# A change to a kernel

A Trainium2 kernel in raw Bass. Each change is traced through the code before it is run; then its result is given, and at the end why.

## The inputs

The reference program's inputs, by name, type and shape:

~~~text
x: float32 [8, 256, 512]
ctx_2048: float32 [8, 256, 512]
mask_BxS2_bk0: bool [8, 256]
L0_xattn_q_w: float32 [512, 512]
L0_xattn_q_b: float32 [512]
L0_xattn_k_w: float32 [512, 512]
L0_xattn_k_b: float32 [512]
L0_xattn_v_w: float32 [512, 512]
L0_xattn_v_b: float32 [512]
L0_xattn_k_img_w: float32 [512, 512]
L0_xattn_k_img_b: float32 [512]
L0_xattn_v_img_w: float32 [512, 512]
L0_xattn_v_img_b: float32 [512]
L0_xattn_o_w: float32 [512, 512]
L0_xattn_o_b: float32 [512]
L0_xattn_norm_q_w: float32 [512]
L0_xattn_norm_k_w: float32 [512]
L0_xattn_norm_k_img_w: float32 [512]
L0_ffn_gate_weight: float32 [64, 512]
L0_ffn_w_gate: float32 [64, 512, 192]
L0_ffn_w_up: float32 [64, 512, 192]
L0_ffn_w_down: float32 [64, 192, 512]
L1_ffn_gate_w: float32 [1408, 512]
L1_ffn_up_w: float32 [1408, 512]
L1_ffn_down_w: float32 [512, 1408]
L1_ffn_gate_s: float32 [1408]
L1_ffn_up_s: float32 [1408]
L1_ffn_down_s: float32 [512]
~~~

## The kernel

This version passes the check below. Parts that the changes do not touch are left out, as marked.

~~~python
from contextlib import ExitStack
import numpy as np
import concourse.bass as bass
from concourse import mybir
F32 = mybir.dt.float32
F32R = mybir.dt.float32r
F16 = mybir.dt.float16
I32 = mybir.dt.int32
U32 = mybir.dt.uint32
U8 = mybir.dt.uint8
ALU = mybir.AluOpType
ACT = mybir.ActivationFunctionType
AX = mybir.AxisListType
P = 128
B, S, D = 8, 256, 512
T = B * S
NT = T // P
TPB = S // P
DC = D // P
NH, HD = 16, 32
HG = P // HD
E, K, I = 64, 8, 192
NBLK = T * K // P + E
GB = 4
NTAB = NBLK + 2 * GB
IB = I - P
NWB = 3
WORDS, WORDS_AT = 3, (1, 9, 17, 25)
F, FC = 1408, 1408 // P
# ... lines 30 to 32 left out
class Steps:
    def __init__(self, nc, ctx, name, names, lag=4):
        self.sem, self.names, self.lag, self.at = ctx.enter_context(nc.semaphore(name)), names, lag, 0
    def start(self, eng):
        eng.sem_inc(self.sem, self.lag * len(self.names))
    def done(self, ins, name):
        assert self.names[self.at] == name, (self.names[self.at], name)
        self.at = (self.at + 1) % len(self.names)
        ins.then_inc(self.sem, 1)
    def value(self, unit, name):
        return (unit + self.lag) * len(self.names) + self.names.index(name) + 1
    def wait(self, eng, unit, name):
        eng.wait_ge(self.sem, self.value(unit, name))
def apart(eng, sem):
    eng.sem_inc(sem, 1)
class Chain:
    def __init__(self, nc, ctx, name, eng=None):
        self.sem, self.n, self.eng = ctx.enter_context(nc.semaphore(name)), 0, eng
# ... lines 51 to 54 left out
def project(nc, x_in, xT_in, ctxT_in, wT_in, rows_in, X, qT, kT, V, ident, scratch, spare_row):
# ... lines 56 to 58 left out
    with ExitStack() as ctx:
        sb = lambda name, shape, dt=F32: ctx.enter_context(nc.sbuf_tensor(name, shape, dt))
        ps = lambda name, shape, dt=F32: ctx.enter_context(nc.psum_tensor(name, shape, dt))
        sem = lambda name: ctx.enter_context(nc.semaphore(name))
        with ExitStack() as arriving:
            raw_w, raw_c, raw_x = [arriving.enter_context(nc.sbuf_tensor(f"raw_{n}", [P, k, DC, w], F32)) for n, k, w in (("w", 3, D), ("c", CBUF, P), ("x", 1, P))]
# ... lines 65 to 77 left out
        s_rows, s_o, s_id, s_mean_w, s_eps, s_apart = sem("p_rows"), sem("p_o"), sem("p_id"), sem("p_mean_w"), sem("p_eps"), sem("p_apart")
        s_high, s_low, s_mean, s_centred, s_qw = sem("p_w_high"), sem("p_w_low"), sem("p_mean"), sem("p_centred"), sem("p_qw")
        peK, peV, peQ = [Steps(nc, ctx, "p_pe" + n, [n]) for n in "kvq"]
        peKT, peQT = [Steps(nc, ctx, "p_pe" + n, [n]) for n in ("kT", "qT")]
        dveC, dveX, dveV = Steps(nc, ctx, "p_dveC", ["low"]), Steps(nc, ctx, "p_dveX", ["low"]), Steps(nc, ctx, "p_dveV", ["vb"])
        dveK, dveQ = Steps(nc, ctx, "p_dveK", ["kb", "kr"]), Steps(nc, ctx, "p_dveQ", ["qb", "qr", "qn"])
        dveS = Steps(nc, ctx, "p_dveS", ["stats", "mv"])
        actC, actX = Steps(nc, ctx, "p_actC", ["high"]), Steps(nc, ctx, "p_actX", ["high"])
        actK, actQ = Steps(nc, ctx, "p_actK", ["sq", "sd", "kn"]), Steps(nc, ctx, "p_actQ", ["sq", "sd"])
        actKT, actQT = Steps(nc, ctx, "p_actKT", ["kT"]), Steps(nc, ctx, "p_actQT", ["qT"])
        poolR = Steps(nc, ctx, "p_poolR", ["var", "rstd"])
# ... lines 89 to 93 left out
        def _(eng):
# ... lines 95 to 132 left out
        def _(eng):
# ... lines 134 to 138 left out
            eng.wait_ge(s_id, 1)
            eng.affine_select(out=ident[:, :], in_=ident[:, :], compare_op=ALU.not_equal, fill=1.0, base=0,
                              pattern=[[-1, P]], channel_multiplier=1).then_inc(s_id, 1)
            eng.wait_ge(s_eps, 2)
            eng.wait_ge(s_o, 16)
            for t in tiles:
                dveS.wait(eng, t, "mv")
                poolR.done(eng.tensor_scalar_add(rstd[:, t:t + 1], mv[:, t % 2, 1:2], LN_EPS), "var")
                poolR.wait(eng, t, "var")
# ... lines 148 to 150 left out
        def _(eng):
            for x in (peK, peV, peQ, peKT, peQT):
                x.start(eng)
            def products(psum, high, low, w, first, ready):
                for c in range(DC):
                    if first:
                        eng.wait_ge(s_low, ORDER.index(w) * DC + c + 1)
# ... lines 158 to 163 left out
            def k(t):
                actC.wait(eng, t, "high")
                actK.wait(eng, t - 1, "kn")
                peK.done(products(pk, ch[:, t % CBUF, :, :], cl[:, t % CBUF, :, :], 1, t == 0, lambda: dveC.wait(eng, t, "low")), "k")
            def v(t):
                dveV.wait(eng, t - 1, "vb")
                peV.done(products(pv, ch[:, t % CBUF, :, :], cl[:, t % CBUF, :, :], 2, t == 0, lambda: None), "v")
            def q(t):
                actX.wait(eng, t, "high")
                dveQ.wait(eng, t - 2, "qn")
                peQ.done(products(pq[t % 2], x_at(t, xh, ch), x_at(t, xl, cl), 0, t == 0, lambda: dveX.wait(eng, t, "low")), "q")
            def turn_k(t):
                actK.wait(eng, t, "kn")
                actKT.wait(eng, t - 1, "kT")
# ... lines 178 to 180 left out
            def turn_q(t):
                dveQ.wait(eng, t, "qn")
                actQT.wait(eng, t - 1, "qT")
# ... lines 184 to 186 left out
            def mean():
                eng.wait_ge(s_mean_w, 1)
# ... lines 189 to 191 left out
                m.then_inc(s_mean, 1)
                eng.wait_ge(s_id, 2)
# ... lines 194 to 214 left out
        def _(eng):
            for x in (actC, actX, actK, actQ, actKT, actQT):
                x.start(eng)
            eng.wait_ge(s_eps, 2)
# ... lines 219 to 225 left out
            def weights(w, ready):
                for c in range(DC):
                    ready(c)
                    eng.activation(Wh[:, w, c, :], raw_w[:, w, c, :], ACT.Copy).then_inc(s_high, 1)
# ... lines 230 to 240 left out
            def k_normed(t):
                deviation(actK, t, dveK, "kb", pk[:, :], kms)
                dveK.wait(eng, t, "kr")
                peKT.wait(eng, t - 1, "kT")
# ... lines 245 to 251 left out
            for s in range(NT - 1):
# ... lines 253 to 260 left out
                if s == 0:
                    weights(0, lambda c: eng.wait_ge(s_centred, c + 1))
# ... lines 263 to 279 left out
        def _(eng):
            for x in (dveC, dveX, dveV, dveK, dveQ, dveS):
                x.start(eng)
            def context(t):
                actC.wait(eng, t, "high")
                dveC.done(eng.tensor_tensor(cl[:, t % CBUF, :, :], raw_c[:, t % CBUF, :, :], ch[:, t % CBUF, :, :].bitcast(F32), ALU.subtract), "low")
            def tokens(n):
                actX.wait(eng, n, "high")
                dveX.done(eng.tensor_tensor(x_at(n, xl, cl), x_at(n, raw_x, raw_c), x_at(n, xh, ch).bitcast(F32), ALU.subtract), "low")
            def weights(w):
                for c in range(DC):
                    eng.wait_ge(s_high, ORDER.index(w) * DC + c + 1)
                    eng.tensor_tensor(Wl[:, w, c, :], raw_w[:, w, c, :], Wh[:, w, c, :].bitcast(F32), ALU.subtract).then_inc(s_low, 1)
            def centred():
                eng.wait_ge(s_mean, 1)
                for c in range(DC):
                    at = raw_w[:, 0, c, :]
                    eng.tensor_tensor(at, at, pq[1][:, :], ALU.subtract).then_inc(s_centred, 1)
            def k_bias(t):
                peK.wait(eng, t, "k")
                dveK.done(eng.tensor_tensor(pk[:, :], pk[:, :], k_row, ALU.add), "kb")
            def k_scale(t):
                actK.wait(eng, t, "sd")
                dveK.done(eng.reciprocal(krs[:, :], kms[:, 1:2]), "kr")
            def v_bias(t):
                peV.wait(eng, t, "v")
                dveV.done(eng.tensor_tensor(V[:, t, :], pv[:, :], v_row, ALU.add), "vb")
            def q_scaled(t):
                peQ.wait(eng, t, "q")
                poolR.wait(eng, tile[t], "rstd")
                dveQ.done(eng.scalar_tensor_tensor(pq[t % 2][:, :], pq[t % 2][:, :], rstd[:, tile[t]:tile[t] + 1], q_row, ALU.mult, ALU.add), "qb")
            def q_normed(t):
                actQ.wait(eng, t, "sd")
                dveQ.done(eng.reciprocal(qrs[:, :], qms[:, 1:2]), "qr")
                dveQ.wait(eng, t, "qr")
                peQT.wait(eng, t - 1, "qT")
                dveQ.done(eng.scalar_tensor_tensor(qn, pq[t % 2][:, :], qrs[:, 0:1], w_row, ALU.mult, ALU.mult), "qn")
            def moments(t):
# ... lines 318 to 320 left out
                dveS.wait(eng, t, "stats")
                poolR.wait(eng, t - 2, "var")
# ... lines 323 to 327 left out
            eng.wait_ge(s_rows, 32)
            for s in range(NT - 1):
# ... lines 330 to 337 left out
                if s == 0:
                    eng.scalar_tensor_tensor(w_row, qn, -HD ** -0.5, w_row, ALU.mult, ALU.mult).then_inc(s_qw, 1)
                if s == 1:
                    weights(0)
                    eng.wait_ge(s_qw, 1)
# ... lines 343 to 353 left out
            q_scaled(NT - 3)
            q_normed(NT - 3)
            k_bias(NT - 1)
            tokens(NT - 1)
            k_scale(NT - 1)
            q_scaled(NT - 2)
            q_normed(NT - 2)
# ... lines 361 to 367 stand in the diff
    SLOTS, BUFS, TURN = UNITS * PAIRS, 4, 3
    ACT_HEAD = 2
    slots = range(SLOTS + 5)
    with ExitStack() as ctx:
        sb = lambda name, shape, dt=F32: ctx.enter_context(nc.sbuf_tensor(name, shape, dt))
        ps = lambda name, shape, dt=F32: ctx.enter_context(nc.psum_tensor(name, shape, dt))
        low, tot, inv = [sb(n, [P, BUFS, PAIR, TPB]) for n in ("low", "tot", "inv")]
# ... lines 375 to 386 left out
        s_words = ctx.enter_context(nc.semaphore("a_words"))
        HIGHS, LOWS = range(8, 8 + DC), range(12, 12 + DC)
        s_wo, s_high = ctx.enter_context(nc.semaphore("a_wo")), ctx.enter_context(nc.semaphore("a_wo_high"))
        block = ctx.enter_context(nc.Block())
        @block.sync
        def _(eng):
# ... lines 393 to 402 left out
            eng.dma_start(ffn_d, a["ffn_dT"].rearrange("p f d -> p (f d)")).then_inc(s_words, 16)
            eng.wait_ge(s_rest, 16 * (NBLK - T * K // P))
# ... lines 405 to 411 left out
        def _(eng):
            for x in (peS, peT, peO):
                x.start(eng)
            def scores(s):
                u, x, b, g = place_of(s)
                actE.wait(eng, s - 2, "E")
                for h in range(TPB):
                    for i in range(PAIR):
                        rows = bass.ts(x * PAIR + i, HD)
                        m = eng.matmul(pS[s % 2][:, i, h, :], qT[rows, g, b * S + h * P:b * S + (h + 1) * P], kT[rows, g, bass.ts(b, S)],
                                       start=True, stop=True)
                peS.done(m, "S")
            def turn(s):
                u, x, b, g = place_of(s)
                for i in range(PAIR):
                    poolN.wait(eng, s, f"N{i}")
                    turned(eng, (s - 1) // PAIRS, (s - 1) % PAIRS * PAIR + i)
                    for kt in range(TPB):
                        for h in range(TPB):
                            m = eng.transpose(pT[i][:, kt, bass.ts(h, P)], prob[:, s % BUFS, i, h, bass.ts(kt, P)], ident[:, :])
                    peT.done(m, f"T{i}")
# ... lines 433 to 450 left out
        def _(eng):
            for x in (dveM, dveR, dveT):
                x.start(eng)
            for s in slots:
                if s < SLOTS:
                    peS.wait(eng, s, "S")
                    actE.wait(eng, s - BUFS, "E")
                    dveM.done(eng.tensor_reduce(low[:, s % BUFS, :, :], pS[s % 2][:, :, :, :], axis=AX.X, op=ALU.min), "M")
                r = s - 1
                if 0 <= r < SLOTS:
                    actE.wait(eng, r, "E")
# ... lines 462 to 473 left out
        def _(eng):
            for x in (actE, actT, actO):
                x.start(eng)
            for s in slots:
# ... lines 478 to 492 left out
                if s in HIGHS:
                    eng.wait_ge(s_wo, 16)
                    eng.activation(Wo[0][:, s - HIGHS[0], :], Wraw[:, s - HIGHS[0], :], ACT.Copy).then_inc(s_high, 1)
# ... lines 496 to 500 left out
        def _(eng):
            poolN.start(eng)
            eng.memset(zero[:, :], 0.0).then_inc(s_zero, 1)
            for s in range(SLOTS):
# ... lines 505 to 508 left out
                if s in LOWS:
                    c = s - LOWS[0]
                    eng.wait_ge(s_high, c + 1)
# ... lines 512 to 519 left out
def route(nc, a, h_dram, X, qT, Wo, L, mask16, cum16, m8, ident):
    tiles, HBUF = range(NT), 4
    THREE = ((0, 0), (0, 1), (1, 0))
    with ExitStack() as ctx:
        sb = lambda name, shape, dt=F32: ctx.enter_context(nc.sbuf_tensor(name, shape, dt))
        ps = lambda name, shape, dt=F32: ctx.enter_context(nc.psum_tensor(name, shape, dt))
        sem = lambda name: ctx.enter_context(nc.semaphore(name))
# ... lines 527 to 532 left out
        s_r, s_h, s_half, s_apart = sem("r_r"), [sem(f"r_h{i}") for i in range(HBUF)], sem("r_half"), sem("r_apart")
        peO, peH, peL = Steps(nc, ctx, "r_peO", ["o"]), Steps(nc, ctx, "r_peH", ["hT"]), Steps(nc, ctx, "r_peL", ["l"])
        dveO, dveX = Steps(nc, ctx, "r_dveO", ["oTl"]), Steps(nc, ctx, "r_dveX", ["x", "stats", "mv"])
        dveS = Steps(nc, ctx, "r_dveS", ["shift"])
        dveB = Steps(nc, ctx, "r_dveB", ["l", "top", "rest", "mask", "cum"])
# ... lines 538 to 541 left out
        def _(eng):
            eng.dma_start(Wr[:, :, :], a["router_wT"]).then_inc(s_r, 16)
            for t in tiles:
                actH.wait(eng, t, "h")
                eng.dma_start(h_dram[bass.ts(t, P), :], h[:, t % HBUF, :]).then_inc(s_h[t % HBUF], 16)
# ... lines 547 to 549 left out
        def _(eng):
# ... lines 551 to 553 left out
            for t in tiles:
                dveX.wait(eng, t, "mv")
# ... lines 556 to 560 left out
        def _(eng):
            for x in (peO, peH, peL):
                x.start(eng)
            def project_out(t):
                dveO.wait(eng, t, "oTl")
                dveX.wait(eng, t - 2, "x")
# ... lines 567 to 571 left out
            def turn(t):
                actH.wait(eng, t, "h")
                actT.wait(eng, t - 2, "hT")
                for c in range(DC):
                    m = eng.transpose(ph[t % 2][:, bass.ts(c, P)], h[:, t % HBUF, bass.ts(c, P)], ident[:, :])
                peH.done(m, "hT")
            def choose(t):
                actT.wait(eng, t, "hT")
                dveB.wait(eng, t - 2, "l")
# ... lines 581 to 593 left out
        def _(eng):
# ... lines 595 to 618 left out
        def _(eng):
# ... lines 620 to 674 left out
def place(nc, a, W, Wgu, ffn_gu, s_ffn, L, mask16, cum16, m8, slot8, w8, blk_tok, endb, blk_tab, tab_dram):
    ROUND = 1.5 * 2.0 ** 23
    with ExitStack() as ctx:
        sb = lambda name, shape, dt=F32: ctx.enter_context(nc.sbuf_tensor(name, shape, dt))
        ps = lambda name, shape, dt=F32: ctx.enter_context(nc.psum_tensor(name, shape, dt))
        sem = lambda name: ctx.enter_context(nc.semaphore(name))
        before, ones16 = sb("before", [P, P], F16), sb("ones16", [P, P], F16)
# ... lines 682 to 694 left out
        bits = [x[:, :, :].bitcast(I32) for x in found]
        prank, pcnt = [ps(f"prank{i}", [P, 512]) for i in range(2)], ps("pcnt", [P, E])
        prow, plist = ps("prow", [P, P]), ps("plist", [P, NTAB + 1])
        s_signs, s_iota, s_count, s_first, s_slot = sem("l_signs"), sem("l_iota"), sem("l_count"), sem("l_first"), sem("l_slot")
        s_row, s_step, s_sub, s_exp, s_mark = sem("l_row"), sem("l_step"), sem("l_sub"), sem("l_exp"), sem("l_mark")
        s_tab, s_tab2, s_apart = sem("l_tab"), sem("l_tab2"), sem("l_apart")
# ... lines 701 to 703 left out
        def _(eng):
# ... lines 705 to 708 left out
            eng.sem_inc(s_signs, 1)
# ... lines 710 to 718 left out
            eng.sem_inc(s_iota, 1)
# ... lines 720 to 723 left out
            eng.tensor_tensor(marked[:, :, :], mask16[:, :, :], order[:, :].unsqueeze(1).to_broadcast([P, NT, E]), ALU.mult).then_inc(s_mark, 1)
# ... lines 725 to 728 left out
        def _(eng):
# ... lines 730 to 747 left out
        def _(eng):
# ... lines 749 to 767 left out
        def _(eng):
            for n in range(NWB):
                W.load(eng, n, n, W.s_landing[n])
            eng.dma_start(Wgu[:, :, :, :].rearrange("p n c f -> p (n c f)").bitcast(F32), ffn_gu).then_inc(s_ffn, 16)
# ... lines 772 to 782 left out
            eng.dma_start(blk_tab[0:1, :], tab_dram.rearrange("(o b) v -> o (b v)", o=1)).then_inc(s_tab2, 16)
            eng.wait_ge(s_tab2, 48)
        @block.vector
        def _(eng):
# ... lines 787 to 789 left out
            eng.tensor_tensor(L[:, :, :], L[:, :, :], m8[:, :, 0:1].to_broadcast([P, NT, E]), ALU.subtract).then_inc(s_sub, 1)
# ... lines 791 to 808 left out
            eng.tensor_scalar(step[:, :, :], blk_f[:, :, :], -1.0, -0.5, ALU.mult, ALU.add).then_inc(s_step, 1)
# ... lines 810 to 821 left out
            eng.sem_inc(s_tab, 1)
# ... lines 823 to 832 left out
            words = L[:, :, :].bitcast(I32)
# ... lines 834 to 851 left out
class ExpertWeights:
    def __init__(self, nc, ctx, a):
        sb = lambda name, shape, dt=F32: ctx.enter_context(nc.sbuf_tensor(name, shape, dt))
        sem = lambda name: ctx.enter_context(nc.semaphore(name))
        self.a = a
        self.raw_gu, self.raw_d = sb("raw_gu", [P, NWB * DC, 2 * I]), sb("raw_d", [P, NWB * 2, D])
        self.gu = [sb(f"wgu_{h}", [P, NWB * DC, 2 * I], F32R) for h in ("high", "low")]
        self.d = [sb(f"wd_{h}", [P, NWB * 2, D], F32R) for h in ("high", "low")]
        self.s_landing = [sem(f"w_landing{u}") for u in range(NWB)] + [sem("w_landing")]
        self.s_raw, self.s_high_gu, self.s_high_d = sem("w_raw"), sem("w_high_gu"), sem("w_high_d")
        self.s_low_gu, self.s_low_d = sem("w_low_gu"), sem("w_low_d")
    def load(self, eng, n, buf, landing):
        eng.dma_start(self.raw_gu[:, bass.ds(buf * DC, DC), :], self.a["exp_gu"][n]).then_inc(landing, 16)
        eng.dma_start(self.raw_d[:, bass.ds(buf * 2, 2), :], self.a["exp_d"][n]).then_inc(landing, 16)
    def landed(self, eng, landing, loads):
        eng.wait_ge(landing, loads * 32)
        eng.sem_inc(self.s_raw, 1)
    def high_gu(self, eng, n, buf):
        eng.wait_ge(self.s_raw, n + 1)
        at = bass.ds(buf * DC, DC)
        eng.activation(self.gu[0][:, at, :], self.raw_gu[:, at, :], ACT.Copy).then_inc(self.s_high_gu, 1)
    def high_d(self, eng, n, buf):
        eng.wait_ge(self.s_raw, n + 1)
        at = bass.ds(buf * 2, 2)
        eng.activation(self.d[0][:, at, :], self.raw_d[:, at, :], ACT.Copy).then_inc(self.s_high_d, 1)
    def low_gu(self, eng, n, buf):
        eng.wait_ge(self.s_high_gu, n + 1)
        at = bass.ds(buf * DC, DC)
        eng.tensor_tensor(self.gu[1][:, at, :], self.raw_gu[:, at, :], self.gu[0][:, at, :].bitcast(F32), ALU.subtract).then_inc(self.s_low_gu, 1)
    def low_d(self, eng, n, buf):
        eng.wait_ge(self.s_high_d, n + 1)
        at = bass.ds(buf * 2, 2)
        eng.tensor_tensor(self.d[1][:, at, :], self.raw_d[:, at, :], self.d[0][:, at, :].bitcast(F32), ALU.subtract).then_inc(self.s_low_d, 1)
# ... lines 885 to 888 left out
    def ready_d(self, eng, n):
        eng.wait_ge(self.s_low_d, n + 1)
def used_groups(eng, endb):
    end = eng.value_load(endb[0:1, E - 1:E], min_val=T * K // P, max_val=NBLK)
    return eng.snap((end + GB - 1) // GB, min_val=T * K // P // GB, max_val=NBLK // GB)
def each_group(eng, begin, groups, one):
    least, four = T * K // P // GB, 4
# ... lines 896 to 898 left out
    with eng.Fori(0, (NBLK // GB - least) // four) as n:
        first = eng.snap(n * four + least, min_val=least, max_val=NBLK // GB - four)
        with eng.If(first < groups):
            with eng.Fori(0, four) as j:
                i = eng.snap(first + j, min_val=least, max_val=NBLK // GB - 1)
                with eng.If(i < groups):
                    one(i)
def norm_scales(nc, ctx, name, eng, link, mv, lnp, s_var, s_root):
    link(eng.tensor_scalar_add(mv[:, :, 1], mv[:, :, 1], LN_EPS))
    eng.sem_inc(s_var, 1)
# ... lines 909 to 915 stand in the diff
        sem = lambda name: ctx.enter_context(nc.semaphore(name))
        idx = [sb(f"idx{n}", [P, GB], U32) for n in range(2)]
        identr, s_identr = sb("identr", [P, P], F32R), sem("m_identr")
        hidTl = sb("hidTl", [P, 2, P], F32R)
        xg, xT = sb("xg", [P, GB, D], F32R), [sb(f"bxT{h}", [P, 2, DC, P], F32R) for h in "hl"]
        act_g, hid, hidTm, y = sb("act_g", [P, 2, I]), sb("hid", [P, 2, I]), sb("hidTm", [P, 2, 2, P], F32R), sb("y", [P, 2, D])
        px, pg, ph, py = [[ps(f"m_{n}{i}", [P, D]) for i in range(2)] for n in ("x", "g", "h", "y")]
        s_g, s_apart = [sem(f"m_g{u}") for u in range(GB)], sem("m_apart")
        s_y, s_clear = [sem(f"m_y{u}") for u in range(2)], sem("m_clear")
        held = spares[:, :, :].rearrange("p i (n d) -> p (i n) d", d=D)
        rounds = [range(WORDS * r, min(WORDS * (r + 1), FC)) for r in range(len(WORDS_AT))]
        s_words, dveD = [sem(f"m_words{r}") for r in range(len(rounds))], Steps(nc, ctx, "m_dveD", ["words"])
        peX, peG = Steps(nc, ctx, "m_peX", ["xT"]), Steps(nc, ctx, "m_peG", ["g"])
        peH, peY = Steps(nc, ctx, "m_peH", ["hT"]), Steps(nc, ctx, "m_peY", ["y"])
        dveX, dveH, dveT = Steps(nc, ctx, "m_dveX", ["xTl"]), Steps(nc, ctx, "m_dveH", ["h"]), Steps(nc, ctx, "m_dveT", ["hTc", "hTl"])
# ... lines 931 to 936 stand in the diff
        def entry(eng, b):
            e = eng.value_load(blk_tab[0:1, bass.ds((b + 2) * 2, 1)], min_val=0, max_val=E - 1)
            return e, eng.snap(e % NWB, min_val=0, max_val=NWB - 1)
        def begun(eng, b, most=E - NWB):
            return eng.value_load(blk_tab[0:1, bass.ds((b + 2) * 2 + 1, 1)], min_val=0, max_val=most)
        def split_next(eng, e, first, part):
            with eng.If(e > 0):
                n = e + (NWB - 1)
                peY.wait(eng, first - 1, "y")
                part(eng, n, n % NWB)
        @block.sync
        def _(eng):
            def one(b, u):
                e = begun(eng, b)
                actY.wait(eng, b, "y")
                eng.dma_start(y_dram[bass.ts(b, P), :], y[:, u % 2, :]).then_inc(s_y[u % 2], 16)
# ... lines 953 to 961 left out
            for u in range(2):
                eng.sem_inc(s_y[u], 16)
            groups = used_groups(eng, endb)
            for r, chunks in enumerate(rounds):
                if r > 0:
                    dveD.wait(eng, chunks[0] - 1, "words")
                for n, f in enumerate(chunks):
                    eng.dma_start(held[:, n, :], ffn_d[:, bass.ts(f, D)]).then_inc(s_words[r], 16)
# ... lines 970 to 975 left out
            for u in range(2):
                eng.wait_ge(s_y[u], groups * 32 + 16)
            apart(eng, s_apart)
        @block.gpsimd
        def _(eng):
            poolI.start(eng)
            def name(i, half):
                poolI.done(eng.tensor_copy(idx[half][:, :], blk_tok[:, bass.ds(i * GB, GB)]), "idx")
            def gather(i, u, half):
                if u == 0:
                    poolI.wait(eng, i, "idx")
                peX.wait(eng, (i - 1) * GB + u, "xT")
# ... lines 988 to 993 stand in the diff
                gather(0, u, 0)
            def ahead(i, half):
                for u in range(GB):
                    eng.wait_ge(s_g[u], (i + 1) * 16)
                    gather(i + 1, u, 1 - half)
                name(i + 2, half)
            least, four = T * K // P // GB, 4
            with eng.Fori(0, least // 2) as n:
                for half in range(2):
                    ahead(n * 2 + half, half)
            with eng.Fori(0, (NBLK // GB - least) // four) as n:
                first = eng.snap(n * four + least, min_val=least, max_val=NBLK // GB - four)
                with eng.If(first < groups):
                    with eng.Fori(0, four // 2) as j:
                        for half in range(2):
# ... lines 1009 to 1014 stand in the diff
        @block.tensor
        def _(eng):
            for x in (peX, peG, peH, peY):
                x.start(eng)
            def turn(b, u, n):
                eng.wait_ge(s_g[u], n * 16)
                dveX.wait(eng, b - 2, "xTl")
                for c in range(DC):
                    m = eng.transpose(px[u % 2][:, bass.ts(c, P)].bitcast(F32R), xg[:, u, bass.ts(c, P)], identr[:, :])
                peX.done(m, "xT")
            def needs(b, e):
                return [(sem, eng.snap(value)) for sem, value in ((W.s_low_gu, e + 1), (dveX.sem, dveX.value(b, "xTl")))]
            def gate_up(b, u, e, buf, needed):
                for sem, value in needed:
                    eng.wait_ge(sem, value)
# ... lines 1030 to 1083 left out
        def _(eng):
            for x in (dveX, dveH, dveT):
                x.start(eng)
            eng.sem_inc(dveB.sem, dveB.lag - 1)
            eng.sem_inc(dveD.sem, dveD.lag - 1)
            def turned(b, u):
                actX.wait(eng, b, "xTh")
# ... lines 1091 to 1107 left out
            eng.tensor_copy(identr[:, :], ident[:, :]).then_inc(s_identr, 1)
            dveB.done(eng.memset(low_bits[:, :], 0), "bits")
            dveD.done(eng.memset(held[:, WORDS, :].bitcast(I32), 0), "words")
            eng.wait_ge(s_ffn, 16)
# ... lines 1112 to 1122 left out
            def group(i):
# ... lines 1124 to 1126 left out
                with eng.If(i < 2 * FC):
                    dveB.wait(eng, i - 1, "bits")
                    dveB.done(eng.tensor_tensor(low_bits[:, :], low_bits[:, :], all_bits[:, bass.ts(eng.snap(i % (2 * FC), min_val=0, max_val=2 * FC - 1), D)], ALU.bitwise_or), "bits")
            used = used_groups(eng, endb)
            begin = 0
            for r, chunks in enumerate(rounds):
                with eng.Fori(begin, WORDS_AT[r]) as i:
                    group(i)
                eng.wait_ge(s_words[r], 16 * len(chunks))
                begin = WORDS_AT[r] + len(chunks)
                with eng.Fori(WORDS_AT[r], begin) as i:
                    group(i)
                    dveD.wait(eng, i + (chunks[0] - 1 - WORDS_AT[r]), "words")
# ... lines 1140 to 1145 stand in the diff
                x.start(eng)
            def turned(b, u):
                peX.wait(eng, b, "xT")
                peG.wait(eng, b - 2, "g")
                actX.done(eng.activation(xT[0][:, u % 2, :, :], px[u % 2][:, :].rearrange("p (c n) -> p c n", c=DC), ACT.Copy), "xTh")
            def silu(b, u):
                peG.wait(eng, b, "g")
                dveH.wait(eng, b - 2, "h")
                actS.done(eng.activation(act_g[:, u % 2, :], pg[u % 2][:, 0:I], ACT.Silu), "silu")
# ... lines 1155 to 1159 left out
            def out(b, u, stored):
                peY.wait(eng, b, "y")
                if stored is not None:
                    eng.wait_ge(s_y[u % 2], stored)
# ... lines 1164 to 1187 left out
def finish(nc, a, out, y_dram, X, spares, spare, slot8, w8, Wgu, Wdn, ffn_d, low_bits, s_ffn, ident):
# ... lines 1189 to 1193 left out
    with ExitStack() as ctx:
        sb = lambda name, shape, dt=F32: ctx.enter_context(nc.sbuf_tensor(name, shape, dt))
        ps = lambda name, shape, dt=F32: ctx.enter_context(nc.psum_tensor(name, shape, dt))
        sem = lambda name: ctx.enter_context(nc.semaphore(name))
        G = sb("G", [P, TPB, K, D])
        memT, mem = sb("memT_sb", [P, DC, S]), sb("mem_sb", [P, TPB, D])
        open8, neg, valid = sb("mask_b", [P, B, S], U8), sb("neg", [P, S]), sb("valid", [P, B])
# ... lines 1201 to 1203 left out
        x3T = spare[1].rearrange("p (i c n) -> p i c n", i=TPB, c=DC)
# ... lines 1205 to 1210 left out
        ones, minus_half = sb("f_ones", [P, 1]), sb("minus_half", [P, TPB])
        odd_f, odd, exact = sb("odd_f", [P, D]), sb("odd", [P, 1]), sb("exact", [1, 1], I32)
        px, py = [[ps(f"f_{n}{i}", [P, D]) for i in range(2)] for n in ("x", "y")]
        pgu, psc = [ps(f"f_g{i}", [P, D]) for i in range(GUB)], ps("f_sc", [P, TPB, S])
        ppT = px[0][:, :].rearrange("p (i n) -> p i n", i=TPB)
        s_g, s_m, s_s, s_apart = [[sem(f"f_g{i}_{k}") for k in range(K)] for i in TI], sem("f_m"), sem("f_s"), sem("f_apart")
        s_mem, s_o = sem("f_mem"), [sem(f"f_o{i}") for i in TI]
        s_odd, s_sum, s_exact = sem("f_odd"), sem("f_sum"), sem("f_exact")
        each = lambda *names: [f"{n}{i}" for n in names for i in TI]
        poolH = Steps(nc, ctx, "f_poolH", [f"l{f}" for f in fs])
        poolR, poolR4 = Steps(nc, ctx, "f_poolR", ["eps", "rstd"]), Steps(nc, ctx, "f_poolR4", ["eps4", "rstd4"])
        peC = Steps(nc, ctx, "f_peC", each("x3T", "s", "pT", "r", "x4T"))
        peG, peY = Steps(nc, ctx, "f_peG", [f"g{f}" for f in fs]), Steps(nc, ctx, "f_peY", each("y"))
        dveA = Steps(nc, ctx, "f_dveA", [f"k{k}_{i}" for k in range(K) for i in TI] + each("st", "mv") + ["shift"])
        dveC = Steps(nc, ctx, "f_dveC", ["neg"] + each("sc", "max", "nmax", "inv", "invv", "x", "st4", "mv4") + ["shift4"] + each("x4Tl"))
        dveH = Steps(nc, ctx, "f_dveH", [f"h{f}" for f in fs])
        dveY = Steps(nc, ctx, "f_dveY", [n for i in TI for n in (f"s{i}", f"o{i}")])
        actC = Steps(nc, ctx, "f_actC", each("n", "x3T", "e", "pT") + each("n4_", "x4Th"))
# ... lines 1229 to 1236 left out
        def _(eng):
            eng.dma_start(open8[:, :, :], a["mask"].unsqueeze(0).to_broadcast([P, B, S])).then_inc(s_m, 16)
            for s in s_o:
                eng.sem_inc(s, 16)
            def load(b):
                eng.dma_start(memT[:, :, :], a["memT"][:, b, :, :]).then_inc(s_mem, 16)
                eng.dma_start(mem[:, :, :], a["mem"][:, bass.ts(b, TPB), :]).then_inc(s_mem, 16)
# ... lines 1244 to 1247 left out
            dveA.wait(eng, 0, f"k{K - 1}_{TPB - 1}")
            eng.dma_start(Wdn[:, :, :].rearrange("p f d -> p (f d)").bitcast(F32), ffn_d).then_inc(s_ffn, 16)
            peC.wait(eng, 0, f"r{TPB - 1}")
            load(1)
            def one(b, more, more2):
# ... lines 1253 to 1255 left out
                for i in TI:
                    dveY.wait(eng, b, f"o{i}")
                    eng.dma_start(out[bass.ts(b * TPB + i, P), :], o[:, i, :]).then_inc(s_o[i], 16)
# ... lines 1259 to 1262 left out
        def _(eng):
            for x in (poolH, poolR, poolR4):
                x.start(eng)
            places = [(i, k) for k in range(K) for i in TI]
            def gather(b, which):
                for i, k in which:
                    if b > 0:
                        dveA.wait(eng, b - 1, f"k{k}_{i}")
                        apart(eng, s_apart)
                    t = b * TPB + i
                    eng.indirect_dma_start(G[:, i, k, :], None, y_dram,
                                           bass.IndirectOffsetOnAxis(ap=slot8[:, t, k:k + 1], axis=0)).then_inc(s_g[i][k], 16)
# ... lines 1275 to 1277 left out
            def deviations(b, step, written, tag, m, ln):
                written.wait(eng, b, f"mv{tag}{TPB - 1}")
                apart(eng, s_apart)
                step.done(eng.tensor_scalar_add(ln[:, :, 0], m[:, :, 1], LN_EPS), "eps" + tag)
                step.wait(eng, b, "eps" + tag)
                step.done(eng.tensor_tensor(ln[:, :, 0], ln[:, :, 0], minus_half[:, :], ALU.pow), "rstd" + tag)
            def deviations_a(b):
# ... lines 1285 to 1291 stand in the diff
            gather(1, places[4:])
            deviations_4(0)
            deviations_a(1)
            gather(2, places)
            for b in range(B):
                n = 0
                for f in fs:
# ... lines 1299 to 1301 left out
                    if b < B - 3:
                        gather(b + 3, places[n:n + GATHERS.get(f, 0)])
                        n += GATHERS.get(f, 0)
                if b < B - 3:
                    gather(b + 3, places[n:n + 4])
# ... lines 1307 to 1311 left out
        def _(eng):
            for x in (peC, peG, peY):
                x.start(eng)
            def turn(b, step, ready):
                for i in TI:
                    actC.wait(eng, b, f"{ready}{i}")
                    if step == "x3T":
                        dveC.wait(eng, b - 1, f"x4Tl{i}")
                    else:
                        dveC.wait(eng, b, f"x{i}")
                    for c in range(DC):
                        m = eng.transpose(px[i][:, bass.ts(c, P)], xn[:, i, bass.ts(c, P)], ident[:, :])
                    peC.done(m, f"{step}{i}")
            def scores(b):
                eng.wait_ge(s_mem, (b + 1) * 32)
                for i in TI:
                    actC.wait(eng, b, f"x3T{i}")
                    dveC.wait(eng, b - 1, f"sc{TPB - 1}")
                    for c in range(DC):
                        m = eng.matmul(psc[:, i, :], x3T[:, i, c, :], memT[:, c, :], start=c == 0, stop=c == DC - 1)
                    peC.done(m, f"s{i}")
            def turn_probs(b):
                for i in TI:
                    actC.wait(eng, b, f"e{i}")
                    for kt in range(TPB):
                        m = eng.transpose(ppT[:, i, bass.ts(kt, P)], pr[:, i, bass.ts(kt, P)], ident[:, :])
                    peC.done(m, f"pT{i}")
            def read(b):
                actC.wait(eng, b, f"pT{TPB - 1}")
                for i in TI:
# ... lines 1342 to 1356 stand in the diff
                for f in fs:
                    if more and f in beside:
                        beside[f]()
                    if f < GUB:
                        dveH.wait(eng, b - 1, f"h{[x for x in fs if x % GUB == f][-1]}")
                    else:
                        dveH.wait(eng, b, f"h{f - GUB}")
                    for n in range(2):
                        for c in range(DC):
                            for part, x in enumerate(x4T):
                                m = eng.matmul(pgu[f % GUB][:, bass.ts(n, S)], Wgu[:, n, c, bass.ts(f, P)].bitcast(way), x[:, c, :].bitcast(way),
                                               start=c == 0 and part == 0, stop=c == DC - 1 and part == 1)
                    peG.done(m, f"g{f}")
            def down(b, more, way):
                eng.wait_ge(s_ffn, 32)
# ... lines 1372 to 1383 left out
            def one(b, more, way):
                dveC.wait(eng, b, f"x4Tl{TPB - 1}")
# ... lines 1386 to 1392 left out
            at = [x.at for x in (peC, peG, peY)]
            with eng.If(all_exact > 0):
                batches(F32R)
            for x, n in zip((peC, peG, peY), at):
                x.at = n
            with eng.If(all_exact < 1):
                batches(F32)
        @block.vector
        def _(eng):
            for x in (dveA, dveC, dveH, dveY):
# ... lines 1403 to 1415 stand in the diff
                    written.wait(eng, b, last.format(i))
                    apart(eng, s_apart)
                    step.done(eng.bn_stats(st[:, i, :], X[:, b * TPB + i, :]), f"st{tag}{i}")
                for i in TI:
                    step.wait(eng, b, f"st{tag}{i}")
                    apart(eng, s_apart)
                    step.done(eng.bn_aggr(m[:, i, :], st[:, i, :]), f"mv{tag}{i}")
            def scales(b, step, rstd, tag, m, ln):
                rstd.wait(eng, b, "rstd" + tag)
                step.done(eng.scalar_tensor_tensor(ln[:, :, 1], m[:, :, 0], -1.0, ln[:, :, 0], ALU.mult, ALU.mult), "shift" + tag)
            def moments_a(b):
                moments(b, dveA, "", f"k{K - 1}_{{}}", dveA, stats, mv)
            def scales_a(b):
                scales(b, dveA, poolR, "", mv, lnp)
            def negatives(b):
                dveC.wait(eng, b - 1, f"sc{TPB - 1}")
                dveC.done(eng.tensor_scalar(neg[:, :], open8[:, b, :], 1.0, 1e30, ALU.subtract, ALU.mult), "neg")
            def maxima(b):
                dveC.wait(eng, b, "neg")
                peC.wait(eng, b, f"s{TPB - 1}")
                for i in TI:
                    actC.wait(eng, b - 1, f"e{i}")
                    dveC.done(eng.scalar_tensor_tensor(score[:, i, :], psc[:, i, :], D ** -0.5, neg[:, :], ALU.mult, ALU.add), f"sc{i}")
                for i in TI:
                    dveC.wait(eng, b, f"sc{i}")
                    dveC.done(eng.tensor_reduce(nmax[:, i, 0:1], score[:, i, :], axis=AX.X, op=ALU.max), f"max{i}")
                for i in TI:
                    dveC.wait(eng, b, f"max{i}")
                    dveC.done(eng.tensor_scalar_mul(nmax[:, i, 1:2], nmax[:, i, 0:1], -1.0), f"nmax{i}")
            def inverses(b):
                for i in TI:
                    actC.wait(eng, b, f"e{i}")
                    dveC.done(eng.reciprocal(inv[:, i:i + 1], tot[:, i:i + 1]), f"inv{i}")
                for i in TI:
                    dveC.wait(eng, b, f"inv{i}")
                    dveC.done(eng.tensor_tensor(inv[:, i:i + 1], inv[:, i:i + 1], valid[:, bass.ds(b, 1)], ALU.mult), f"invv{i}")
            def add_read(b):
                for i in TI:
                    dveC.wait(eng, b, f"invv{i}")
# ... lines 1455 to 1460 left out
            def moments_4(b):
                moments(b, dveC, "4", "x{}", dveC, stats4, mv4)
            def scales_4(b):
                scales(b, dveC, poolR4, "4", mv4, lnp4)
            def low(b):
                for i in TI:
                    actC.wait(eng, b, f"x4Th{i}")
                    at = bass.ts(i, P)
                    dveC.done(eng.tensor_tensor(x4T[1][:, :, at], px[i][:, :].rearrange("p (c n) -> p c n", c=DC),
                                                x4T[0][:, :, at].bitcast(F32), ALU.subtract), f"x4Tl{i}")
            def store(b, i):
                peY.wait(eng, b, f"y{i}")
                eng.wait_ge(s_o[i], (b + 1) * 16)
# ... lines 1474 to 1501 stand in the diff
            add(1, adds[9:11])
            low(0)
            add(1, adds[11:])
            moments_a(1)
            scales_a(1)
            eng.wait_ge(s_s, 48)
            def one(b, more, more2):
                beside = {0: negatives, 1: maxima, 5: read_in, 6: moments_4, 8: scales_4}
                n = 0
                for f in fs:
                    actG.wait(eng, b, f"g{f}")
                    if f < 2:
                        poolH.wait(eng, b - 1, f"l{FC - 2 + (f + 1) % 2}")
# ... lines 1515 to 1534 left out
        def _(eng):
            for x in (actC, actG, actH):
                x.start(eng)
            def norm(b, written, tag, ln, step):
                written.wait(eng, b, "shift" + tag)
                for i in TI:
                    if tag:
                        peC.wait(eng, b, f"x3T{i}")
# ... lines 1543 to 1548 left out
            def turned_3(b):
                for i in TI:
                    peC.wait(eng, b, f"x3T{i}")
                    peC.wait(eng, b - 1, f"s{i}")
                    actC.done(eng.activation(x3T[:, i, :, :], px[i][:, :].rearrange("p (c n) -> p c n", c=DC), ACT.Copy), f"x3T{i}")
            def exps(b):
                for i in TI:
                    dveC.wait(eng, b, f"nmax{i}")
                    peC.wait(eng, b - 1, f"pT{i}")
                    dveC.wait(eng, b - 1, f"inv{i}")
# ... lines 1559 to 1577 left out
            def one(b, more, more2):
                beside = {0: turned_3, 1: exps, 3: turned_probs}
                for f in fs:
                    peG.wait(eng, b, f"g{f}")
                    if f < 2:
                        dveH.wait(eng, b - 1, f"h{FC - 2 + f}")
# ... lines 1584 to 1597 left out
def build(nc, a, out):
    h_dram = nc.dram_tensor("h_rows", (T, D), F32).ap()
    y_dram = nc.dram_tensor("y_rows", (NBLK * P, D), F32).ap()
    tab_dram = nc.dram_tensor("block_table", (NTAB, 2), I32).ap()
    ffn_gu, ffn_d = nc.dram_tensor("ffn_gu_words", (P, 2 * DC * F), F32).ap(), nc.dram_tensor("ffn_d_words", (P, FC * D), F32).ap()
    with ExitStack() as ctx:
        sb = lambda name, shape, dt=F32, ctx=ctx: ctx.enter_context(nc.sbuf_tensor(name, shape, dt))
        X, ident = sb("X", [P, NT, D]), sb("ident", [P, P])
        slot8, w8 = sb("slot8", [P, NT, K], U32), sb("w8", [P, NT, K])
        blk_tok, endb, blk_tab = sb("blk_tok", [P, NTAB], U32), sb("endb", [P, E], I32), sb("blk_tab", [1, 2 * NTAB], I32)
        spares = sb("spares", [P, 2, NT * E])
        spare = [spares[:, i, :] for i in range(2)]
        L = spare[0].rearrange("p (t e) -> p t e", t=NT)
        mask16, cum16 = [spare[1].bitcast(F16).rearrange("p (n t e) -> p n t e", n=2, t=NT)[:, n, :, :] for n in range(2)]
        low_bits = sb("low_bits", [P, D], I32)
        m8 = low_bits[:, 0:NT * K].bitcast(F32).rearrange("p (t k) -> p t k", t=NT)
        with ExitStack() as first:
            qT, kT, V = sb("qT", [P, DC, T], ctx=first), sb("kT", [P, DC, T], ctx=first), sb("V", [P, NT, D], ctx=first)
            used_up = project(nc, a["x"], a["xT"], a["ctxT"], a["attn_wT"], a["rows"], X, qT, kT, V, ident, spares, low_bits[:, :].bitcast(F32))
            Wraw, Wo = sb("wo_raw", [P, DC, D], ctx=first), [sb(f"wo_{h}", [P, DC, D], F32R, ctx=first) for h in ("high", "low")]
            attend(nc, a, used_up, qT, kT, V, Wraw, Wo, ident, y_dram, ffn_gu, ffn_d)
            route(nc, a, h_dram, X, qT, Wo, L, mask16, cum16, m8, ident)
        Wgu = sb("ffn_gu", [P, 2, DC, F], F32R)
        s_ffn = ctx.enter_context(nc.semaphore("s_ffn"))
# ... lines 1622 to 1628 stand in the diff
    f = {k: np.ascontiguousarray(v) for k, v in i.items()}
    chunks = lambda wT: np.ascontiguousarray(wT.reshape(-1, P, wT.shape[-1]).transpose(1, 0, 2))
    tok = f["ctx_2048"].reshape(NT, P, DC, P)
    mem = f["ctx_2048"].reshape(B, S, DC, P)
    down = f["L0_ffn_w_down"]
    gu = np.concatenate([f["L0_ffn_w_gate"], f["L0_ffn_w_up"]], axis=2)
    return {
# ... lines 1636 to 1641 left out
        "exp_gu": np.ascontiguousarray(gu.reshape(E, DC, P, 2 * I).transpose(0, 2, 1, 3)),
        "exp_d": np.stack([down[:, 0:P], np.concatenate([down[:, P:I]] * 2, axis=1)], axis=2),
# ... lines 1644 to 1663 left out
~~~

## The check

Each version is built for the chip and then run in the instruction-level simulator with its race detector on. The run must end, and the outputs must be finite and agree with the reference within bounds. A version can fail by a data race, a semaphore race, a deadlock, NaN or inf, wrong values, a read of memory that it has not written, or a refusal by the build. The simulator fills memory that was never written with NaN and refuses most reads of bytes that still belong to an earlier tile.

## Change 1, to the kernel above

~~~diff
--- before.py
+++ after.py
@@ -361,7 +361,7 @@
             q_scaled(NT - 1)
             q_normed(NT - 1)
             v_bias(NT - 1)
-    return [s_qw, s_mean, s_centred] + [x.sem for x in (peK, peV, peQ, peKT, peQT, dveC, dveX, dveV, dveK, dveQ, dveS, actC, actX, actK, actQ, actKT, actQT, poolR)]
+    return [s_qw, s_mean, s_centred, s_high, s_low, s_mean_w, s_eps, s_id, s_o, s_rows] + [x.sem for x in (peK, peV, peQ, peKT, peQT, dveC, dveX, dveV, dveK, dveQ, dveS, actC, actX, actK, actQ, actKT, actQT, poolR)]
 def attend(nc, a, used_up, qT, kT, V, Wraw, Wo, ident, y_dram, ffn_gu, ffn_d):
     GH, PAIR, UNITS = range(HG), 2, B * DC
     PAIRS = HG // PAIR
@@ -909,7 +909,7 @@
     eng.wait_ge(s_root, 1)
     link(eng.reciprocal(lnp[:, :, 0], lnp[:, :, 0]))
     link(eng.scalar_tensor_tensor(lnp[:, :, 1], mv[:, :, 0], -1.0, lnp[:, :, 0], ALU.mult, ALU.mult))
-def experts(nc, h_dram, y_dram, W, Wgu, ffn_d, spares, low_bits, s_ffn, blk_tok, endb, blk_tab, ident):
+def experts(nc, h_dram, y_dram, W, Wgu, ffn_d, X, slot8, w8, spares, low_bits, s_ffn, blk_tok, endb, blk_tab, ident):
     with ExitStack() as ctx:
         sb = lambda name, shape, dt=F32: ctx.enter_context(nc.sbuf_tensor(name, shape, dt))
         ps = lambda name, shape, dt=F32: ctx.enter_context(nc.psum_tensor(name, shape, dt))
@@ -931,6 +931,10 @@
         actX, actS = Steps(nc, ctx, "m_actX", ["xTh"]), Steps(nc, ctx, "m_actS", ["silu"])
         actT, actY = Steps(nc, ctx, "m_actT", ["hTh"]), Steps(nc, ctx, "m_actY", ["y"])
         poolI = Steps(nc, ctx, "m_poolI", ["idx"])
+        firsts, early = range(TPB), range(K - 1)
+        raw_rows = [W.raw_gu[:, :, :].rearrange("p c f -> p (c f)")[:, bass.ts(n, D)] for n in range(NWB * DC * 2 * I // D)] + [W.raw_d[:, n, :] for n in range(NWB * 2)]
+        held_rows = {(i, k): raw_rows[k * TPB + i] for k in early for i in firsts}
+        s_early, dveE = [sem(f"m_early{k}") for k in early], Steps(nc, ctx, "m_dveE", [f"k{k}_{i}" for k in early for i in firsts])
         dveB = Steps(nc, ctx, "m_dveB", ["bits"])
         block = ctx.enter_context(nc.Block())
         THREE = ((0, 0), (0, 1), (1, 0))
@@ -988,6 +992,7 @@
                 apart(eng, s_apart)
                 eng.indirect_dma_start(xg[:, u, :].bitcast(F32), None, h_dram, bass.IndirectOffsetOnAxis(ap=idx[half][:, u:u + 1], axis=0)).then_inc(s_g[u], 16)
             groups = used_groups(eng, endb)
+            ends = [eng.value_load(endb[0:1, E - K + k:E - K + k + 1], min_val=E - K + k + 1, max_val=NBLK) for k in early]
             name(0, 0)
             name(1, 1)
             for u in range(GB):
@@ -1009,6 +1014,14 @@
                             i = eng.snap(first + j * 2 + half, min_val=least, max_val=NBLK // GB - 1)
                             with eng.If(i < groups):
                                 ahead(i, half)
+            eng.wait_ge(W.s_low_gu, E)
+            eng.wait_ge(W.s_low_d, E)
+            for k in early:
+                eng.wait_ge(s_y[0], (ends[k] + 1) // 2 * 16 + 16)
+                eng.wait_ge(s_y[1], ends[k] // 2 * 16 + 16)
+                apart(eng, s_apart)
+                for i in firsts:
+                    eng.indirect_dma_start(held_rows[i, k], None, y_dram, bass.IndirectOffsetOnAxis(ap=slot8[:, i, k:k + 1], axis=0)).then_inc(s_early[k], 16)
             for u in range(GB):
                 eng.wait_ge(s_g[u], (groups + 1) * 16)
             apart(eng, s_apart)
@@ -1140,6 +1153,16 @@
                     bits = held[:, WORDS, :].bitcast(I32)
                     dveD.done(eng.tensor_tensor(bits, bits, held[:, bass.ds(i - WORDS_AT[r], 1), :].rearrange("p o d -> p (o d)").bitcast(I32), ALU.bitwise_or), "words")
             each_group(eng, begin, used, group)
+            dveB.wait(eng, 2 * FC - 1, "bits")
+            dveD.wait(eng, FC - 1, "words")
+            eng.tensor_tensor(low_bits[:, :], low_bits[:, :], held[:, WORDS, :].bitcast(I32), ALU.bitwise_or)
+            dveE.start(eng)
+            for k in early:
+                eng.wait_ge(s_early[k], 16 * TPB)
+                for i in firsts:
+                    if k > 0:
+                        dveE.wait(eng, 0, f"k{k - 1}_{i}")
+                    dveE.done(eng.scalar_tensor_tensor(X[:, i, :], held_rows[i, k], w8[:, i, k:k + 1], X[:, i, :], ALU.mult, ALU.add), f"k{k}_{i}")
         @block.scalar
         def _(eng):
             for x in (actX, actS, actT, actY):
@@ -1285,7 +1308,7 @@
                 deviations(b, poolR, dveA, "", mv, lnp)
             def deviations_4(b):
                 deviations(b, poolR4, dveC, "4", mv4, lnp4)
-            gather(0, places)
+            gather(0, places[-TPB:])
             Chain(nc, ctx, "f_poolc", eng)(eng.memset(minus_half[:, :], -0.5))
             gather(1, places[:4])
             deviations_a(0)
@@ -1342,15 +1365,15 @@
                     for kt in range(TPB):
                         m = eng.matmul(px[i][:, :], prT[:, i, kt, :], mem[:, kt, :], start=kt == 0, stop=kt == TPB - 1)
                     peC.done(m, f"r{i}")
+            turn(0, "x3T", "n")
+            scores(0)
             eng.wait_ge(s_odd, 1)
-            eng.matmul(psc[0:1, 0, 0:1], odd[:, :], ones[:, :], start=True, stop=True).then_inc(s_sum, 1)
-            turn(0, "x3T", "n")
+            eng.matmul(py[0][0:1, 0:1], odd[:, :], ones[:, :], start=True, stop=True).then_inc(s_sum, 1)
+            turn_probs(0)
+            read(0)
             eng.wait_ge(s_exact, 1)
             apart(eng, s_apart)
             all_exact = eng.value_load(exact[0:1, 0:1], min_val=0, max_val=1)
-            scores(0)
-            turn_probs(0)
-            read(0)
             turn(0, "x4T", "n4_")
             def gate_up(b, more, way):
                 beside = {1: lambda: turn(b + 1, "x3T", "n"), 2: lambda: scores(b + 1), 4: lambda: turn_probs(b + 1), 6: lambda: read(b + 1)}
@@ -1403,13 +1426,11 @@
                 x.start(eng)
             link = Chain(nc, ctx, "f_link", eng)
             link(eng.memset(ones[:, :], 1.0))
-            eng.wait_ge(s_m, 16)
-            link(eng.tensor_reduce(valid[:, :], open8[:, :, :], axis=AX.X, op=ALU.max))
             def add_expert(b, i, k):
                 t = b * TPB + i
                 if k > 0:
                     dveA.wait(eng, b, f"k{k - 1}_{i}")
-                eng.wait_ge(s_g[i][k], (b + 1) * 16)
+                eng.wait_ge(s_g[i][k], (b + (k == K - 1)) * 16)
                 dveA.done(eng.scalar_tensor_tensor(X[:, t, :], G[:, i, k, :], w8[:, t, k:k + 1], X[:, t, :], ALU.mult, ALU.add), f"k{k}_{i}")
             def moments(b, step, tag, last, written, st, m):
                 for i in TI:
@@ -1474,28 +1495,32 @@
                 dveY.done(eng.tensor_tensor(o[:, i, :], py[i][:, :], ds_[:, :], ALU.mult), f"s{i}")
                 dveY.wait(eng, b, f"s{i}")
                 dveY.done(eng.tensor_tensor(o[:, i, :], o[:, i, :], X[:, b * TPB + i, :], ALU.add), f"o{i}")
-            gathered = spares[:, :, :].rearrange("p i (n d) -> p (i n) d", d=D)[:, WORDS, :].bitcast(I32)
-            def find_exact():
-                link(eng.tensor_tensor(low_bits[:, :], low_bits[:, :], gathered, ALU.bitwise_or))
+            def find_odd():
                 link(eng.tensor_scalar(low_bits[:, :], low_bits[:, :], LOW_BITS, None, ALU.bitwise_and))
                 link(eng.tensor_copy(odd_f[:, :], low_bits[:, :]))
                 link(eng.tensor_reduce(odd[:, :], odd_f[:, :], axis=AX.X, op=ALU.max))
                 eng.sem_inc(s_odd, 1)
+            def find_exact():
                 eng.wait_ge(s_sum, 1)
-                link(eng.tensor_scalar(exact[:, :], psc[0:1, 0, 0:1], 0.0, None, ALU.is_equal))
+                link(eng.tensor_scalar(exact[:, :], py[0][0:1, 0:1], 0.0, None, ALU.is_equal))
                 eng.sem_inc(s_exact, 1)
             adds = [(i, k) for k in range(K) for i in TI]
             def add(b, which):
                 for i, k in which:
                     add_expert(b, i, k)
-            find_exact()
-            add(0, adds)
+            eng.sem_inc(dveA.sem, TPB * (K - 1))
+            dveA.at = TPB * (K - 1)
+            add(0, adds[-TPB:])
             moments_a(0)
             scales_a(0)
+            eng.wait_ge(s_m, 16)
+            link(eng.tensor_reduce(valid[:, :], open8[:, :, :], axis=AX.X, op=ALU.max))
             negatives(0)
-            add(1, adds[:6])
+            find_odd()
+            add(1, adds[:2])
             maxima(0)
-            add(1, adds[6:9])
+            find_exact()
+            add(1, adds[2:9])
             read_in(0)
             moments_4(0)
             scales_4(0)
@@ -1622,7 +1647,7 @@
         with ExitStack() as moe:
             W = ExpertWeights(nc, moe, a)
             place(nc, a, W, Wgu, ffn_gu, s_ffn, L, mask16, cum16, m8, slot8, w8, blk_tok, endb, blk_tab, tab_dram)
-            experts(nc, h_dram, y_dram, W, Wgu, ffn_d, spares, low_bits, s_ffn, blk_tok, endb, blk_tab, ident)
+            experts(nc, h_dram, y_dram, W, Wgu, ffn_d, X, slot8, w8, spares, low_bits, s_ffn, blk_tok, endb, blk_tab, ident)
         Wdn = sb("ffn_d", [P, FC, D], F32R)
         finish(nc, a, out, y_dram, X, spares, spare, slot8, w8, Wgu, Wdn, ffn_d, low_bits, s_ffn, ident)
 def lay_out(i):
~~~

### Trace

1. Hunks, in order.
 - `project`: the returned list gains `s_high, s_low, s_mean_w, s_eps, s_id, s_o, s_rows`.
 - `experts`: signature gains `X, slot8, w8`. New `raw_rows`, `held_rows`, seven `s_early`, `dveE` with 14 names.
 - Pool: seven `ends` loads from `endb`. After the loops it waits on `W.s_low_gu`, `W.s_low_d` and `s_y`, then issues 14 gathers into `held_rows`.
 - Vector tail: waits on `dveB` and `dveD`, ORs into `low_bits`, makes 14 multiply-adds into `X`.
 - `finish` Pool: `gather(0, places[-TPB:])`.
 - `finish` PE: the odd-sum matmul goes to `py[0]`; `scores`, `turn_probs`, `read` move ahead of `s_exact`.
 - `finish` Vector: `valid` moves, the `s_g` count changes, `find_exact` is split, `dveA` is advanced by 14.
 - `build`: call arguments.

2. Shapes of the held rows. `raw_gu` has 3·4·384 = 4608 floats per partition, which is 9 rows of 512. `raw_d` adds 6, giving 15. Largest index used is 6·2+1 = 13. Row 9, (k=4, i=1), is `raw_d[:, 0, :]`. No two pairs share a row, and no SBUF is added.

3. Can a gather overwrite raw weights still being read? `high_gu` reads raw on ScalarE and increments `s_high_gu` at completion; `low_gu` waits `n + 1` there, reads raw, and increments `s_low_gu`. Reaching 64 needs 64 splits. `NWB` = 3 experts are loaded at the start; `split_next` takes `n = e + (NWB-1)`, so e = 1..61 gives n = 3..63, 61 more, in total 64. All raw loads landed before their splits. The two waits for `E` therefore cover every reader and writer. They also can be met: the splits depend on `peY` and on landings, and Pool's own gathers for all used groups are issued earlier in its stream.

4. Are the y rows stored? Block b increments `s_y[b % 2]` by 16 after an initial 16. For ends = 57, even blocks number 29, so the wait is 29·16+16 = 480; odd blocks number 28, so 28·16+16 = 464. Both formulas agree with the code. Two stores sharing one semaphore could make a count ambiguous, since the Trainium skill warns that completions of two in-flight DMAs can mix in one count. Here `out` waits `eng.wait_ge(s_y[u % 2], stored)` before rewriting that y half, and the sync store waits `actY`. The values of `stored` stand in lines left out, but such a wait is what protects the y half, so one store per semaphore is in flight.

5. Why `ends[k]` for column k? If slots are in ascending expert order, column k has K−1−k larger experts after it, so its expert is at most E−K+k, exactly `endb[E - K + k]`. The order comes from the fill of `slot8`, which is left out. The lower bound `E - K + k + 1` needs a block for every expert; the chained `split_next` already depends on each expert beginning.

6. Vector tail. `dveB` receives 3 + 1 + 22 = 26 (least is 32 groups, so i = 0..21 all run); `value(21)` = 21+4+1 = 26. `dveD` receives 3+1+11 = 15; `value(10)` = 15. Both met. `held[:, WORDS, :]` is row 3 of `spares`, and the OR is now done before `finish` reuses `spare[1]` as `x3T`.

7. `dveE`: start 56, then names `k0_0, k0_1, k1_0...` match the loop nest, so the assertion holds. First trip k=0 has no wait; `s_early[0]` must be 32, from two gathers of 16. Middle k=3, i=0 waits `k2_0` = 56+5 = 61. Last k=6, i=1 waits `k5_1` = 68. `X[:, i, :]` is tile t = i, batch 0, and nothing printed in `experts` touches X otherwise. Operands are fp32 SBUF with a `[P,1]` scalar, as in `add_expert`.

8. Does anything order the last `dveE` write with the k=7 add in `finish`? That add waits `k6_i` on `dveA`, which a plain `sem_inc` satisfies, so it proves nothing about X. The Block boundary lies between. The same boundary carries the unsignalled `low_bits` OR. The DMA side is not left to it: Vector waits on all seven `s_early`.

9. `dveA` numbers: 16 + 2 + 2 + 1 = 21 names, start 84. `sem_inc` of 14 gives 98 and `at = 14` points at `k7_0`. The k=7 adds wait `k6_0` = 97 and `k6_1` = 98, met. Pool's `gather(1, places[:4])` waits 85..88, met at once; those G rows have no batch-0 reader now. `gather(1, (0,7))` waits 99, the real k=7 add.

10. `s_g`: for k<7 the first increment belongs to batch 1, so `add_expert(1)` waits 16; for k=7 it waits 32, and batch 0 waits 16. Batch 7 waits 112 and 128. These match 7 and 8 gathers.

11. Deadlock in the new order? PE: `turn`, `scores`, wait `s_odd`, matmul, `turn_probs`, `read`, wait `s_exact`. Vector: k=7 adds, moments, scales, `valid`, `negatives(0)`, `find_odd`, two adds, `maxima(0)`, `find_exact`, seven adds, `read_in(0)`. `s_odd` needs nothing from PE. The two adds need gathers Pool issues before `deviations_a(0)`. `maxima` needs `s1`, issued before PE waits for `s_odd`. `find_exact` needs `s_sum`, issued before `turn_probs`. `turn_probs` needs exps, which need `nmax`, from `maxima`. Adds 2..8 need `gather(1, places[4:])`, which precedes `deviations_4(0)`. No cycle.

12. PSUM `py[0]`: the matmul writes `[0:1, 0:1]` with start; Vector reads it in `find_exact`, links, then raises `s_exact`. PE passes that wait before any `down`, so neither overwrite nor bank conflict arises. `psc` no longer carries the sum, so `scores(0)` is not disturbed.

13. Waits moved: `s_m` now precedes `valid`, still ahead of `negatives(0)`, the first read of `open8`. `valid` is read in `read_in(0)`; the links of `find_odd` stand between. `ones` is linked before `s_odd`.

14. Semaphores: eight are added, and seven extra ones are passed in `used_up`. Their treatment in `attend` is left out. Each has finished its printed `project` role.

15. Weighing: no printed line fails. The riskiest access is the early gather from `y_dram` while later blocks are still stored; the `ends[k]` waits on `s_y` close it if columns ascend by expert. Next is semaphore recycling, unseen. The forecast is a pass.

Verdict before the run: it passes the check (chance of passing: 75 in 100).

### Result

The version passed the check.

## Why change 1 passed

A near version failed with a data race:

~~~text
RaceCondition: Single-core race (core 0)
WRITE(spares) without proper synchronization with prior op READ(spares) which is DVE instruction #1620, but this WRITE is only synchronized with DVE instructions through #1617.
Prior Instruction I-18158 : DVE TensorTensor out=[dt.int32@low_bits_set:[[512, 128], [1, 512]]] in=[dt.int32@low_bits_set:[[512, 128], [1, 512]], dt.int32@spares_set+1536:[[2048, 128], [1, 512]]] op=AluOpType.bitwise_or  update:S[f_link]++1
Current Instruction I-18901 : ACT Activation wait:S[f_peC]>=34 out=[dt.float32@spares_set+1536:[[2048, 128], [1, 512]]] in=[dt.float32@f_x1_set:[[512, 128], [1, 512]], 0, 1, 0] func=ActivationFunctionType.Copy  update:S[f_actC]++1
~~~

From that version to this one:

~~~diff
--- before.py
+++ after.py
@@ -1154,4 +1154,7 @@
                     dveD.done(eng.tensor_tensor(bits, bits, held[:, bass.ds(i - WORDS_AT[r], 1), :].rearrange("p o d -> p (o d)").bitcast(I32), ALU.bitwise_or), "words")
             each_group(eng, begin, used, group)
+            dveB.wait(eng, 2 * FC - 1, "bits")
+            dveD.wait(eng, FC - 1, "words")
+            eng.tensor_tensor(low_bits[:, :], low_bits[:, :], held[:, WORDS, :].bitcast(I32), ALU.bitwise_or)
             dveE.start(eng)
             for k in early:
@@ -1493,7 +1496,5 @@
                 dveY.wait(eng, b, f"s{i}")
                 dveY.done(eng.tensor_tensor(o[:, i, :], o[:, i, :], X[:, b * TPB + i, :], ALU.add), f"o{i}")
-            gathered = spares[:, :, :].rearrange("p i (n d) -> p (i n) d", d=D)[:, WORDS, :].bitcast(I32)
             def find_odd():
-                link(eng.tensor_tensor(low_bits[:, :], low_bits[:, :], gathered, ALU.bitwise_or))
                 link(eng.tensor_scalar(low_bits[:, :], low_bits[:, :], LOW_BITS, None, ALU.bitwise_and))
                 link(eng.tensor_copy(odd_f[:, :], low_bits[:, :]))
~~~

The sensitive place is row `WORDS` (3) of `spares`. It starts at element 3·512 = 1536 and holds the gathered words; in `finish`, `x3T` is cut from `spare[1]`, which starts at 1024, so its second half also starts at 1536.

In the near version the OR over `gathered` was in `find_odd`, after `scales_a(0)`, the `valid` reduction and `negatives(0)`. ScalarE's `x3T` copy waits through `peC` on a transpose of rows normalised after `shift`. The message says the write is synchronized only through DVE #1617, while the OR is #1620. By the printed order #1617 is likely `shift`, followed by `valid`, `neg` and the OR. Nothing makes the copy wait for the OR.

This version runs the OR near the end of `experts`, before the 14 multiply-adds and after `dveB.wait(eng, 2 * FC - 1, "bits")` and `dveD.wait(eng, FC - 1, "words")`, so both inputs are final. It therefore precedes the block's end and `shift`, and `find_odd` no longer reads `spares`. In the kernel before the change, `find_exact()` stood before `add(0, adds)`, so the OR also preceded `shift`.

The deciding rule comes from the message: a write needs synchronization with the earlier read of the same bytes.

The trace in hindsight. The forecast was right. Step 6 decided it: "the OR is now done before `finish` reuses `spare[1]` as `x3T`"; step 8 names the block boundary that carries the unsignalled OR. The near run confirms that this was a real hazard, though step 15 ranked the early gather as riskiest.

Step 11 is false in "Adds 2..8 need `gather(1, places[4:])`": adds 2 and 3 are served by `places[:4]`, only 4 to 8 need the later gather. The absence of a cycle stands. Step 13 is false in calling `negatives(0)` "the first read of `open8`": the `valid` reduction just before it reads `open8` first, and the `s_m` wait stands ahead of both, so the conclusion holds.

Step 5 rested on the fill of `slot8`, step 4 on the values of `stored`, and step 14 on `attend`, all left out. The pass settles these doubts for the simulated run; the chip was not run.

To carry over. When a read of a shared scratch buffer is moved later in an engine's stream, check which signal the buffer's next writer on another engine actually waits for, and whether the read still comes before it.
